# A change to a kernel

A Trainium2 kernel in raw Bass. Each change is traced through the code before it is run; then its result is given, and at the end why.

## The inputs

From the reference program:

~~~python
kernel_name = 'mk_adj_seq_d2_adj_r2_86c053'
~~~

The reference program's inputs, by name, type and shape:

~~~text
x: float32 [4096, 128]
adj: int32 [4096, 4096]
L0_gnn_w_qkv: float32 [128, 384]
L0_gnn_w_proj: float32 [128, 128]
L0_gnn_b_proj: float32 [128]
L0_gnn_w1: float32 [128, 512]
L0_gnn_b1: float32 [512]
L0_gnn_w2: float32 [512, 128]
L0_gnn_b2: float32 [128]
L0_gnn_g1: float32 [128]
L0_gnn_be1: float32 [128]
L0_gnn_g2: float32 [128]
L0_gnn_be2: float32 [128]
L1_gnn_w_qkv: float32 [128, 384]
L1_gnn_w_proj: float32 [128, 128]
L1_gnn_b_proj: float32 [128]
L1_gnn_w1: float32 [128, 512]
L1_gnn_b1: float32 [512]
L1_gnn_w2: float32 [512, 128]
L1_gnn_b2: float32 [128]
L1_gnn_g1: float32 [128]
L1_gnn_be1: float32 [128]
L1_gnn_g2: float32 [128]
L1_gnn_be2: float32 [128]
~~~

## The kernel

This version passes the check below.

~~~python
from contextlib import ExitStack
import concourse.bass as bass
from concourse import mybir
ALU = mybir.AluOpType
ACT = mybir.ActivationFunctionType
AXIS = mybir.AxisListType
F32 = mybir.dt.float32
F32R = mybir.dt.float32r
BF16 = mybir.dt.bfloat16
I32 = mybir.dt.int32
U32 = mybir.dt.uint32
P = 128
N = 4096
HEADS, HD = 8, 16
PAIRS = HEADS // 2
FF = 512
LAYERS = 2
EPS = 1e-5
SCALE = HD ** -0.5
MASKED = -(2.0 ** 100)
FAR = 69.0
LOWEST = -3e38
TILE = 512
NB = N // TILE
NS = TILE // P
MT = N // P
CHUNK = 512
NC = N // CHUNK
KROWS = 3 * HD
BROWS = KROWS + 2
VW = HD + 1
A_BANKS = 3
P_SLOTS = 4
Q_SLOTS = 3
M_SLOTS = 6
N_SLOTS = 8
ADJ_SLOTS = 4
LAG = 2
LEAD = 16
PASSES = NB * 2
UNITS = NS * NC * 4
JOBS, JOB_AT = [], {}
def _turn(p):
    for pair in (p % 2 * 2, p % 2 * 2 + 1):
        JOB_AT["turn", p // 2, pair] = len(JOBS)
        JOBS.append(("turn", p, 0, 0, pair))
for _p in range(PASSES):
    for _u in range(UNITS):
        if _p > 0 and _u == 4:
            _turn(_p - 1)
        _q, _mb, _j = _u // (4 * NC), _u // 4 % NC, _u % 4
        JOB_AT["score", _p, _q, _mb, _j] = len(JOBS)
        JOBS.append(("score", _p, _q, _mb, _j))
_turn(PASSES - 1)
NJ = len(JOBS)
FIRST_JOBS = UNITS + 2 + LEAD
STEPS = PASSES * MT
def jobs_before(t):
    p, r = t // MT, t % MT
    return min(FIRST_JOBS + p * (UNITS + 2) + 4 * r + min(r, 2), NJ)
def step_of_job(j):
    return (j - FIRST_JOBS) * MT / (UNITS + 2)
def visit_jobs(v):
    p, q, mb = v // (NS * NC), v // NC % NS, v % NC
    return JOB_AT["score", p, q, mb, 0], JOB_AT["score", p, q, mb, 3]
C_QK, C_V, C_PROJ, C_W1, C_W2 = 0, 1024, 1152, 1280, 1792
C_BP, C_B2, C_G1, C_BE1, C_G2, C_BE2, C_B1 = 2304, 2432, 2560, 2561, 2562, 2563, 2564
WCOLS = 2568
S_Q, S_K, S_ONES = 0, 1, 2
def gnn_kernel(nc, x, adj, adj_t, weights, signs, ident, ident_f, out):
    ctx = ExitStack()
    with ctx:
        def sb(name, shape, dt):
            return ctx.enter_context(nc.sbuf_tensor(name, shape, dt))
        def sem(name):
            return ctx.enter_context(nc.semaphore(name))
        q_dram = nc.dram_tensor("q_dram", (NB, P, PAIRS, TILE), F32, kind="Internal").ap()
        m01_dram = nc.dram_tensor("m01_dram", (NB * MT, P, TILE), I32, kind="Internal").ap()
        mn_dram = nc.dram_tensor("mn_dram", (NB * NS * NC, P, CHUNK), BF16, kind="Internal").ap()
        mt_dram = nc.dram_tensor("mt_dram", (NB * MT, P, TILE), BF16, kind="Internal").ap()
        o_dram = nc.dram_tensor("attn_dram", (NB, P, 2, TILE), F32, kind="Internal").ap()
        idb = sb("idb", [P, P], BF16)
        idf = sb("idf", [P, P], F32)
        sgn = sb("sgn", [P, 4], F32)
        minus_half = sb("minus_half", [P, NS], F32)
        far = sb("far", [P, 1], F32)
        wts = sb("wts", [P, WCOLS], F32)
        k_t = sb("k_t", [P, PAIRS, N], F32R)
        q_t = sb("q_t", [P, Q_SLOTS, PAIRS, TILE], F32R)
        v_sb = sb("v_sb", [P, MT * HEADS * VW + 16], F32)
        v_rows = v_sb[:, 0:MT * HEADS * VW].rearrange("p (t h d) -> p t h d", t=MT, d=VW)
        adj_in = sb("adj_in", [P, ADJ_SLOTS, CHUNK], I32)
        mask01 = sb("mask01", [P, M_SLOTS, TILE], I32)
        mask_n = sb("mask_n", [P, N_SLOTS, CHUNK], BF16)
        spill = sb("spill", [P, A_BANKS, TILE], BF16)
        pmax = sb("pmax", [P, 2, NS * 4, NC], F32)
        neg = sb("neg", [P, NS * 4], F32)
        neg_hi = sb("neg_hi", [P, NS * 4], F32)
        stage = sb("stage", [P, NS * 2, P], F32)
        o_sb = sb("o_sb", [P, 2, TILE], F32)
        arena = sb("arena", [P, P_SLOTS * 4 * TILE + MT * TILE // 2], F32)
        p_buf = arena[:, 0:P_SLOTS * 4 * TILE].rearrange("p (s j c) -> p s j c", s=P_SLOTS, j=4)
        mask_t = arena[:, P_SLOTS * 4 * TILE:].bitcast(BF16).rearrange("p (s c) -> p s c", s=MT)
        at = [0]
        def carve(cols):
            a = arena[:, at[0]:at[0] + cols]
            at[0] += cols
            return a
        xt = carve(2 * NS * P).rearrange("p (s t c) -> p s t c", s=2, t=NS)
        xn = carve(2 * NS * P).rearrange("p (s t c) -> p s t c", s=2, t=NS)
        xn_t = carve(2 * TILE).rearrange("p (s c) -> p s c", s=2)
        stats = carve(NS * 6).rearrange("p (t c) -> p t c", t=NS)
        mv = carve(2 * NS * 2).rearrange("p (s t c) -> p s t c", s=2, t=NS)
        ve = carve(NS)
        rstd = carve(2 * NS).rearrange("p (s t) -> p s t", s=2)
        shared = at[0]
        t1 = carve(4 * TILE).rearrange("p (s c) -> p s c", s=4)
        q_out = carve(2 * PAIRS * TILE).rearrange("p (s i c) -> p s i c", s=2, i=PAIRS)
        at[0] = shared
        o_in = carve(2 * TILE).rearrange("p (a c) -> p a c", a=2)
        rsum = carve(NS * HEADS)
        attn = carve(NS * P)
        attn_t = carve(TILE)
        x2 = carve(NS * P)
        x2_b = carve(2 * NS * P).rearrange("p (s c) -> p s c", s=2)
        x3 = carve(NS * P)
        g_t = carve(4 * TILE).rearrange("p (f c) -> p f c", f=4)
        PS = ctx.enter_context(nc.psum_tensor("PS", [P, 8, TILE], F32))
        ps_b, ps_o, ps_a = PS[:, 0:4, :], PS[:, 4, :], PS[:, 5:8, :]
        loaded, w_here, x_copied, set_up, phase_end = (
            sem("loaded"), sem("w_here"), sem("x_copied"), sem("set_up"), sem("phase_end"))
        x_loaded = [sem("x_loaded_0"), sem("x_loaded_1")]
        var_ready, rstd_ready = sem("var_ready"), sem("rstd_ready")
        xn_ready, xn_turned, xn_kept = sem("xn_ready"), sem("xn_turned"), sem("xn_kept")
        qk_ready, t1_ready, qk_kept, v_ready, v_kept = (
            sem("qk_ready"), sem("t1_ready"), sem("qk_kept"), sem("v_ready"), sem("v_kept"))
        q_stored = [sem("q_stored_0"), sem("q_stored_1")]
        q_loaded = [sem(f"q_loaded_{i}") for i in range(Q_SLOTS)]
        adj_loaded = [sem(f"adj_loaded_{i}") for i in range(ADJ_SLOTS)]
        mn_stored = [sem(f"mn_stored_{i}") for i in range(N_SLOTS)]
        mn_loaded = [sem(f"mn_loaded_{i}") for i in range(N_SLOTS)]
        adjt_loaded = [sem(f"adjt_loaded_{i}") for i in range(M_SLOTS)]
        n_made, mask01_made, t_made, p_masked = sem("n_made"), sem("mask01_made"), sem("t_made"), sem("p_masked")
        m01_stored, mt_stored = [sem(f"m01_stored_{i}") for i in range(M_SLOTS)], sem("mt_stored")
        mt_loaded = [sem(f"mt_loaded_{i}") for i in range(4)]
        a_scored, a_done, neg_ready = sem("a_scored"), sem("a_done"), sem("neg_ready")
        half_added = sem("half_added")
        b_scored, b_exped, pv_done, o_kept = sem("b_scored"), sem("b_exped"), sem("pv_done"), sem("o_kept")
        o_stored = [sem("o_stored_0"), sem("o_stored_1")]
        o_loaded, o_turned, attn_ready = sem("o_loaded"), sem("o_turned"), sem("attn_ready")
        attn_turned, attn_kept, proj_ready, proj_taken = (
            sem("attn_turned"), sem("attn_kept"), sem("proj_ready"), sem("proj_taken"))
        hid_ready, gelu_done, ff_ready, x3_ready, out_stored = (
            sem("hid_ready"), sem("gelu_done"), sem("ff_ready"), sem("x3_ready"), sem("out_stored"))
        def phase_barrier(eng, n):
            eng.drain().then_inc(phase_end, 1)
            eng.wait_ge(phase_end, 5 * n)
        NV = PASSES * NS * NC
        def visit_step(v):
            return step_of_job(visit_jobs(v)[0])
        def tile_of(v):
            return v // (2 * NS * NC) * NS * NC + v % (NS * NC)
        def rows_made(L, v):
            return L == 0 and v // (NS * NC) % 2 == 0
        ROWS_MADE = [sum(rows_made(0, u) for u in range(v)) for v in range(NV + 1)]
        def rows_loads(L, v):
            before = sum(not rows_made(l, u) for l in range(L) for u in range(v % N_SLOTS, NV, N_SLOTS))
            return before + sum(not rows_made(L, u) for u in range(v % N_SLOTS, v + 1, N_SLOTS))
        def rows_stores(v):
            return sum(rows_made(0, u) for u in range(v % N_SLOTS, v + 1, N_SLOTS))
        def pooled(L, t):
            return L > 0 or t // MT % 2 == 1 or t % 2 == 1
        def made(L, t):
            return L == 0 and t // MT % 2 == 0
        POOLED = [[sum(pooled(L, u) for u in range(t)) for t in range(STEPS + 1)] for L in range(LAYERS)]
        MADE = [sum(made(0, u) for u in range(t)) for t in range(STEPS + 1)]
        def masked_before(L, t):
            return sum(POOLED[l][STEPS] for l in range(L)) + POOLED[L][t]
        def fills(L, t):
            return sum(len(range(t % M_SLOTS, STEPS, M_SLOTS)) for _ in range(L)) + t // M_SLOTS + 1
        def stores(t):
            return sum(made(0, u) for u in range(t % M_SLOTS, t + 1, M_SLOTS))
        NTT = NB * MT
        block = ctx.enter_context(nc.Block())
        @block.sync
        def _(sp):
            sp.dma_start(out.rearrange("(a b) c -> a (b c)", a=P), x.rearrange("(a b) c -> a (b c)", a=P)).then_inc(x_copied, 16)
            def x_rows(g):
                return out[g * TILE:(g + 1) * TILE, :].rearrange("(t p) c -> p t c", p=P)
            def load_adj(v):
                m, i = ROWS_MADE[v], tile_of(v)
                if m >= ADJ_SLOTS:
                    sp.wait_ge(n_made, m - ADJ_SLOTS + 1)
                sp.dma_start(adj_in[:, m % ADJ_SLOTS, :],
                             adj[i // NC * P:(i // NC + 1) * P, i % NC * CHUNK:(i % NC + 1) * CHUNK]
                             ).then_inc(adj_loaded[m % ADJ_SLOTS], 16)
            def store_rows(v):
                slot = v % N_SLOTS
                sp.wait_ge(n_made, ROWS_MADE[v + 1])
                sp.dma_start(mn_dram[tile_of(v)], mask_n[:, slot, :]).then_inc(mn_stored[slot], 16)
            def load_rows(L, v):
                slot, u = v % N_SLOTS, v - N_SLOTS
                if u >= 0:
                    sp.wait_ge(a_done, L * NJ + visit_jobs(u)[1] + 1)
                    if rows_made(L, u):
                        sp.wait_ge(mn_stored[slot], rows_stores(u) * 16)
                if L == 0:
                    u = v - NS * NC
                    sp.wait_ge(mn_stored[u % N_SLOTS], rows_stores(u) * 16)
                sp.dma_start(mask_n[:, slot, :], mn_dram[tile_of(v)]).then_inc(mn_loaded[slot], 16)
            def load_t(L, t):
                nb, s, slot = t // (2 * MT), t % MT, t % M_SLOTS
                if t >= M_SLOTS:
                    sp.wait_ge(p_masked, masked_before(L, t - M_SLOTS + 1))
                    if made(L, t - M_SLOTS):
                        sp.wait_ge(t_made, MADE[t - M_SLOTS + 1])
                        sp.wait_ge(m01_stored[slot], stores(t - M_SLOTS) * 16)
                if made(L, t):
                    src = adj_t[s * P:(s + 1) * P, nb * TILE:(nb + 1) * TILE]
                else:
                    if L == 0:
                        sp.wait_ge(m01_stored[(t - MT) % M_SLOTS], stores(t - MT) * 16)
                    src = m01_dram[nb * MT + s]
                sp.dma_start(mask01[:, slot, :], src).then_inc(adjt_loaded[slot], 16)
            def store_masks(t):
                nb, s, slot = t // (2 * MT), t % MT, t % M_SLOTS
                sp.wait_ge(mask01_made, MADE[t + 1])
                sp.dma_start(m01_dram[nb * MT + s], mask01[:, slot, :]).then_inc(m01_stored[slot], 16)
                sp.wait_ge(t_made, MADE[t + 1])
                sp.dma_start(mt_dram[nb * MT + s], mask_t[:, s, :]).then_inc(mt_stored, 16)
            def load_added(L, i):
                nb, s = i // MT, i % MT
                if i >= 4:
                    sp.wait_ge(mt_loaded[i % 4], i // 4 * 16)
                if nb > 0:
                    sp.wait_ge(b_scored, L * 2 * STEPS + 2 * ((nb - 1) * 2 * MT + MT + s) + 2)
                sp.dma_start(mask_t[:, s, :], mt_dram[i]).then_inc(mt_loaded[i % 4], 16)
            def load_q(L, nb):
                if nb >= Q_SLOTS:
                    sp.wait_ge(b_scored, L * 2 * STEPS + (nb - Q_SLOTS + 1) * 4 * MT)
                slot = (L * NB + nb) % Q_SLOTS
                sp.dma_start(q_t[:, slot].rearrange("p i c -> p (i c)").bitcast(F32),
                             q_dram[nb].rearrange("p i c -> p (i c)")).then_inc(q_loaded[slot], 16)
            def store_o(L, i):
                gi = L * 2 * NB + i
                sp.wait_ge(o_kept, gi + 1)
                sp.dma_start(o_dram[i // 2, :, i % 2, :], o_sb[:, gi % 2, :]).then_inc(o_stored[gi % 2], 16)
            for L in range(LAYERS):
                if L > 0:
                    sp.wait_ge(ff_ready, L * NB)
                sp.dma_start(wts[:], weights[L]).then_inc(w_here, 16)
                if L == 0:
                    sp.wait_ge(x_copied, 16)
                for g in range(NB + 2):
                    gi, gx = L * NB + g, 2 * L * NB + g
                    if g < NB:
                        if gx >= 2:
                            sp.wait_ge(xn_ready, gx - 1)
                        sp.dma_start(xt[:, gx % 2], x_rows(g)).then_inc(x_loaded[gx % 2], 16)
                    if g >= 2:
                        sp.wait_ge(qk_kept, (gi - 2) * 2 * PAIRS + PAIRS)
                        sp.dma_start(q_dram[g - 2].rearrange("p i c -> p (i c)"),
                                     q_out[:, g % 2].rearrange("p i c -> p (i c)")).then_inc(q_stored[g % 2], 16)
                sp.wait_ge(q_stored[0], (L + 1) * NB // 2 * 16)
                sp.wait_ge(q_stored[1], (L + 1) * NB // 2 * 16)
                phase_barrier(sp, 3 * L + 1)
                order = [(visit_step(v) - N_SLOTS + 1.6, "r", v) for v in range(NV) if not rows_made(L, v)]
                order += [(visit_step(v) - 6.5, "a", v) for v in range(NV) if rows_made(L, v)]
                order += [(visit_step(v) - 1.8, "w", v) for v in range(NV) if rows_made(L, v)]
                order += [(t - M_SLOTS + 2.2, "t", t) for t in range(STEPS)]
                if L == 0:
                    order += [(t - 1, "s", t) for t in range(STEPS) if made(L, t)]
                else:
                    order += [(i // MT * 2 * MT + i % MT - 8, "m", i) for i in range(NTT)]
                for nb in range(NB):
                    order.append((step_of_job(JOB_AT["score", 2 * nb, 0, 0, 0]) - 12, "q", nb))
                for i in range(2 * NB):
                    order.append(((i + 1) * MT + 4, "o", i))
                for _, kind, i in sorted(order):
                    if kind == "r":
                        load_rows(L, i)
                    if kind == "a":
                        load_adj(i)
                    if kind == "w":
                        store_rows(i)
                    if kind == "t":
                        load_t(L, i)
                    if kind == "s":
                        store_masks(i)
                    if kind == "m":
                        load_added(L, i)
                    if kind == "q":
                        load_q(L, i)
                    if kind == "o":
                        store_o(L, i)
                sp.wait_ge(o_stored[0], (L + 1) * NB * 16)
                sp.wait_ge(o_stored[1], (L + 1) * NB * 16)
                if L == 0:
                    for slot in range(N_SLOTS):
                        sp.wait_ge(mn_stored[slot], sum(rows_made(0, v) for v in range(slot, NV, N_SLOTS)) * 16)
                    sp.wait_ge(mt_stored, NTT * 16)
                    for slot in range(M_SLOTS):
                        sp.wait_ge(m01_stored[slot], sum(made(0, u) for u in range(slot, STEPS, M_SLOTS)) * 16)
                phase_barrier(sp, 3 * L + 2)
                for g in range(NB + 3):
                    gi, gx = L * NB + g, (2 * L + 1) * NB + g
                    if g < NB:
                        if gi >= 1:
                            sp.wait_ge(o_turned, gi)
                        sp.dma_start(o_in, o_dram[g]).then_inc(o_loaded, 16)
                        sp.wait_ge(xn_ready, gx - 1)
                        sp.dma_start(xt[:, gx % 2], x_rows(g)).then_inc(x_loaded[gx % 2], 16)
                    if g >= 3:
                        sp.wait_ge(x3_ready, gi - 2)
                        sp.dma_start(x_rows(g - 3), x3.rearrange("p (t c) -> p t c", t=NS)).then_inc(out_stored, 16)
                sp.wait_ge(out_stored, (L + 1) * NB * 16)
                phase_barrier(sp, 3 * L + 3)
        @block.tensor
        def _(pe):
            pe.wait_ge(set_up, 2)
            added = [0]
            def turn_normed(gx):
                pe.wait_ge(xn_ready, gx + 1)
                if gx >= 2:
                    pe.wait_ge(xn_kept, gx - 1)
                for t in range(NS):
                    mm = pe.transpose(PS[:, gx % 2, t * P:(t + 1) * P], xn[:, gx % 2, t, :], idf[:])
                mm.then_inc(xn_turned, 1)
            def project_group(gi, gx):
                pe.wait_ge(xn_kept, gx + 1)
                for i in range(2 * PAIRS):
                    k = gi * 2 * PAIRS + i
                    if k >= 4:
                        pe.wait_ge(qk_kept, k - 3)
                    pe.matmul(PS[:, 2 + i % 4, :], wts[:, C_QK + i * P:C_QK + (i + 1) * P], xn_t[:, gx % 2, :],
                              start=True, stop=True).then_inc(qk_ready, 1)
                if gi >= 2:
                    pe.wait_ge(v_kept, gi - 1)
                for t in range(NS):
                    mm = pe.matmul(PS[:, 6 + gi % 2, t * P:(t + 1) * P], xn_t[:, gx % 2, t * P:(t + 1) * P],
                                   wts[:, C_V:C_PROJ], start=True, stop=True)
                mm.then_inc(v_ready, 1)
            def project(L):
                turn_normed(2 * L * NB)
                for g in range(NB):
                    gi, gx = L * NB + g, 2 * L * NB + g
                    if g + 1 < NB:
                        turn_normed(gx + 1)
                    project_group(gi, gx)
            def a_job(L, j):
                kind, p, q, mb, i = JOBS[j]
                base, gb = L * NJ, L * NB + p // 2
                bank = ps_a[:, j % A_BANKS, :]
                if j >= A_BANKS:
                    pe.wait_ge(a_done, base + j - A_BANKS + 1)
                if kind == "score":
                    if p % 2 == 0 and q == 0 and mb == 0 and i == 0:
                        pe.wait_ge(q_loaded[gb % Q_SLOTS], (gb // Q_SLOTS + 1) * 16)
                    pair, r0 = p % 2 * 2 + i // 2, 64 * (i % 2)
                    pe.matmul(bank, q_t[r0:r0 + KROWS, gb % Q_SLOTS, pair, q * P:(q + 1) * P],
                              k_t[r0:r0 + KROWS, pair, mb * TILE:(mb + 1) * TILE], start=True, stop=True).then_inc(a_scored, 1)
                else:
                    if i % 2 == 0:
                        pe.wait_ge(neg_ready, L * PASSES + p + 1)
                    for t in range(NS):
                        mm = pe.transpose(bank[:, t * P:(t + 1) * P], stage[:, t * 2 + i % 2, :], idf[:])
                    mm.then_inc(a_scored, 1)
            def gather_v(L, t):
                quad, s = t // MT % 2, t % MT
                pe.wait_ge(b_exped, L * 2 * STEPS + 2 * t + 2)
                if pooled(L, t):
                    pe.wait_ge(p_masked, masked_before(L, t + 1))
                if s == 0:
                    done = L * 2 * NB + t // MT
                    if done > 0:
                        pe.wait_ge(o_kept, done)
                for j in range(4):
                    h = 4 * quad + j
                    mm = pe.matmul(ps_o[32 * j:32 * j + 32, :], v_sb[:, (s * HEADS + h) * VW:(s * HEADS + h) * VW + 32],
                                   p_buf[:, t % P_SLOTS, j, :], start=s == 0, stop=s == MT - 1, skip_group_check=True)
                mm.then_inc(pv_done, 1)
            def score_b(L, t, j):
                nb, quad, s = t // (2 * MT), t // MT % 2, t % MT
                r0, pair = 64 * (j % 2), 2 * quad + j // 2
                return pe.matmul(ps_b[:, j, :], k_t[r0:r0 + BROWS, pair, s * P:(s + 1) * P],
                                 q_t[r0:r0 + BROWS, (L * NB + nb) % Q_SLOTS, pair, :],
                                 start=True, stop=j >= 2 and pooled(L, t))
            def add_mask(s, j, part):
                r0 = 64 * part
                return pe.matmul(ps_b[:, j, :], idb[r0:r0 + 64, :], mask_t[r0:r0 + 64, s, :],
                                 start=False, stop=part != j % 2)
            def b_step(L, t):
                nb, quad, s = t // (2 * MT), t // MT % 2, t % MT
                jobs = range(jobs_before(t), jobs_before(t + 1))
                for j in jobs[:2]:
                    a_job(L, j)
                if L == 0:
                    pe.wait_ge(t_made, nb * MT + s + 1)
                else:
                    pe.wait_ge(mt_loaded[s % 4], (nb * MT + s) // 4 * 16 + 16)
                if t > 0:
                    pe.wait_ge(b_exped, L * 2 * STEPS + 2 * t - 1)
                if s == 0:
                    pe.wait_ge(a_done, L * NJ + JOB_AT["turn", nb, 2 * quad + 1] + 1)
                score_b(L, t, 0), score_b(L, t, 1)
                if len(jobs) >= 4:
                    add_mask(s, 0, 0), add_mask(s, 1, 1).then_inc(half_added, 1)
                    added[0] += 1
                    if t > 0:
                        pe.wait_ge(b_exped, L * 2 * STEPS + 2 * t)
                    score_b(L, t, 2), score_b(L, t, 3)
                    pe.wait_ge(half_added, added[0])
                    if pooled(L, t):
                        add_mask(s, 1, 0), add_mask(s, 0, 1).then_inc(b_scored, 2)
                        for j in jobs[2:]:
                            a_job(L, j)
                    else:
                        add_mask(s, 1, 0), add_mask(s, 0, 1).then_inc(b_scored, 1)
                        add_mask(s, 2, 0), add_mask(s, 3, 1).then_inc(half_added, 1)
                        added[0] += 1
                        for j in jobs[2:]:
                            a_job(L, j)
                        pe.wait_ge(half_added, added[0])
                        add_mask(s, 3, 0), add_mask(s, 2, 1).then_inc(b_scored, 1)
                else:
                    for j in range(2):
                        mm = pe.matmul(ps_b[:, j, :], idb[:], mask_t[:, s, :], start=False, stop=True)
                    mm.then_inc(b_scored, 1)
                    for j in jobs[2:]:
                        a_job(L, j)
                    if t > 0:
                        pe.wait_ge(b_exped, L * 2 * STEPS + 2 * t)
                    score_b(L, t, 2)
                    mm = score_b(L, t, 3)
                    if not pooled(L, t):
                        for j in range(2, 4):
                            mm = pe.matmul(ps_b[:, j, :], idb[:], mask_t[:, s, :], start=False, stop=True)
                    mm.then_inc(b_scored, 1)
                if t >= LAG:
                    gather_v(L, t - LAG)
            def attend(L):
                for j in range(FIRST_JOBS):
                    a_job(L, j)
                for t in range(STEPS):
                    b_step(L, t)
                for t in range(STEPS - LAG, STEPS):
                    gather_v(L, t)
            def turn_o(gi):
                pe.wait_ge(o_loaded, (gi + 1) * 16)
                if gi > 0:
                    pe.wait_ge(attn_kept, gi)
                    pe.wait_ge(proj_taken, gi)
                for t in range(NS):
                    for half in range(2):
                        i = 2 * t + half
                        mm = pe.transpose(PS[:, 1 + i // 4, (i % 4) * P:(i % 4 + 1) * P],
                                          o_in[:, half, t * P:(t + 1) * P], idf[:])
                mm.then_inc(o_turned, 1)
            def turn_attn(gi):
                pe.wait_ge(attn_ready, gi + 1)
                for t in range(NS):
                    mm = pe.transpose(PS[:, 1, t * P:(t + 1) * P], attn[:, t * P:(t + 1) * P], idf[:])
                mm.then_inc(attn_turned, 1)
            def project_attn(gi):
                pe.wait_ge(attn_kept, gi + 1)
                for t in range(NS):
                    mm = pe.matmul(PS[:, 2, t * P:(t + 1) * P], attn_t[:, t * P:(t + 1) * P],
                                   wts[:, C_PROJ:C_W1], start=True, stop=True)
                mm.then_inc(proj_ready, 1)
            def turn_normed_2(gx):
                pe.wait_ge(xn_ready, gx + 1)
                pe.wait_ge(xn_kept, gx)
                for t in range(NS):
                    mm = pe.transpose(PS[:, 0, t * P:(t + 1) * P], xn[:, gx % 2, t, :], idf[:])
                mm.then_inc(xn_turned, 1)
            def hidden(gi, gx, f):
                if f == 0:
                    pe.wait_ge(xn_kept, gx + 1)
                if gi > 0:
                    pe.wait_ge(gelu_done, gi * 4 - 3 + f)
                pe.matmul(PS[:, 4 + f, :], wts[:, C_W1 + f * P:C_W1 + (f + 1) * P], xn_t[:, gx % 2, :],
                          start=True, stop=True).then_inc(hid_ready, 1)
            def second_layer(gi, half):
                if half == 0:
                    pe.wait_ge(gelu_done, gi * 4 + 4)
                    if gi > 0:
                        pe.wait_ge(x3_ready, gi)
                for t in (2 * half, 2 * half + 1):
                    for f in range(4):
                        mm = pe.matmul(PS[:, 3, t * P:(t + 1) * P], g_t[:, f, t * P:(t + 1) * P],
                                       wts[:, C_W2 + f * P:C_W2 + (f + 1) * P], start=f == 0, stop=f == 3)
                if half == 1:
                    mm.then_inc(ff_ready, 1)
            def feed_forward(L):
                gi0, gx0 = L * NB, (2 * L + 1) * NB
                for g in range(2):
                    turn_o(gi0 + g)
                    turn_attn(gi0 + g)
                    project_attn(gi0 + g)
                turn_normed_2(gx0)
                for g in range(NB):
                    for f in range(4):
                        hidden(gi0 + g, gx0 + g, f)
                    if g + 2 < NB:
                        turn_o(gi0 + g + 2)
                    if g + 1 < NB:
                        turn_normed_2(gx0 + g + 1)
                    second_layer(gi0 + g, 0)
                    if g + 2 < NB:
                        turn_attn(gi0 + g + 2)
                    second_layer(gi0 + g, 1)
                    if g + 2 < NB:
                        project_attn(gi0 + g + 2)
            for L in range(LAYERS):
                pe.wait_ge(w_here, 16 * (L + 1))
                project(L)
                phase_barrier(pe, 3 * L + 1)
                attend(L)
                phase_barrier(pe, 3 * L + 2)
                feed_forward(L)
                phase_barrier(pe, 3 * L + 3)
        @block.scalar
        def _(act):
            act.dma_start(idb[:], ident).then_inc(loaded, 16)
            act.dma_start(idf[:], ident_f).then_inc(loaded, 16)
            act.dma_start(sgn[:], signs).then_inc(loaded, 16)
            act.wait_ge(loaded, 48)
            act.drain().then_inc(set_up, 1)
            def keep_normed(gx, bank, scale_col, bias_col):
                act.wait_ge(xn_turned, gx + 1)
                nc.scalar.activation(xn_t[:, gx % 2, :], PS[:, bank, :], ACT.Identity, bias=wts[:, bias_col:bias_col + 1],
                                     scale=wts[:, scale_col:scale_col + 1]).then_inc(xn_kept, 1)
            def round_qk(gi):
                for i in range(2 * PAIRS):
                    k = gi * 2 * PAIRS + i
                    act.wait_ge(qk_ready, k + 1)
                    if k >= 4:
                        act.wait_ge(qk_kept, k - 3)
                    dst = t1[:, i % 4, :].bitcast(F32R)
                    if i < PAIRS:
                        nc.scalar.activation(dst, PS[:, 2 + i % 4, :], ACT.Copy).then_inc(t1_ready, 1)
                    else:
                        nc.scalar.activation(dst, PS[:, 2 + i % 4, :], ACT.Identity, bias=sgn[:, S_ONES:S_ONES + 1],
                                             scale=1.0).then_inc(t1_ready, 1)
            def keep_v(gi, g):
                act.wait_ge(v_ready, gi + 1)
                nc.scalar.activation(
                    v_rows[:, g * NS:(g + 1) * NS, :, 0:HD],
                    PS[:, 6 + gi % 2, :].rearrange("p (t h d) -> p t h d", t=NS, d=HD), ACT.Copy).then_inc(v_kept, 1)
            def project(L):
                keep_normed(2 * L * NB, 0, C_G1, C_BE1)
                for g in range(NB):
                    gi, gx = L * NB + g, 2 * L * NB + g
                    if g + 1 < NB:
                        if g >= 1:
                            act.wait_ge(v_ready, gi)
                        keep_normed(gx + 1, (gx + 1) % 2, C_G1, C_BE1)
                    round_qk(gi)
                    keep_v(gi, g)
            def exp_pair(L, t, half):
                k = L * 2 * STEPS + 2 * t + half
                act.wait_ge(b_scored, k + 1)
                if half == 0 and t >= P_SLOTS:
                    act.wait_ge(pv_done, L * STEPS + t - P_SLOTS + 1)
                nc.scalar.activation(p_buf[:, t % P_SLOTS, 2 * half:2 * half + 2, :], ps_b[:, 2 * half:2 * half + 2, :],
                                     ACT.Exp, scale=SCALE).then_inc(b_exped, 1)
            def keep_o(L, i):
                gi = L * 2 * NB + i
                act.wait_ge(pv_done, L * STEPS + (i + 1) * MT)
                if gi >= 2:
                    act.wait_ge(o_stored[gi % 2], gi // 2 * 16)
                nc.scalar.copy(o_sb[:, gi % 2, :], ps_o[:, :]).then_inc(o_kept, 1)
            def mask_rows(v):
                m, slot, u = ROWS_MADE[v], v % N_SLOTS, v - N_SLOTS
                act.wait_ge(adj_loaded[m % ADJ_SLOTS], (m // ADJ_SLOTS + 1) * 16)
                if u >= 0:
                    act.wait_ge(a_done, visit_jobs(u)[1] + 1)
                    if rows_made(0, u):
                        act.wait_ge(mn_stored[slot], rows_stores(u) * 16)
                nc.scalar.activation(mask_n[:, slot, :], adj_in[:, m % ADJ_SLOTS, :].bitcast(U32), ACT.Exp,
                                     bias=far[:], scale=MASKED).then_inc(n_made, 1)
            def attend(L):
                visits = [v for v in range(NV) if rows_made(L, v)]
                made = 0
                while made < len(visits) and visit_step(visits[made]) < 3:
                    mask_rows(visits[made])
                    made += 1
                for t in range(STEPS):
                    exp_pair(L, t, 0)
                    if t > LAG and t % MT == LAG:
                        keep_o(L, t // MT - 1)
                    exp_pair(L, t, 1)
                    while made < len(visits) and visit_step(visits[made]) - 3 < t + 1:
                        mask_rows(visits[made])
                        made += 1
                keep_o(L, 2 * NB - 1)
            def keep_attn(gi):
                act.wait_ge(attn_turned, gi + 1)
                if gi > 0:
                    act.wait_ge(proj_ready, gi)
                nc.scalar.copy(attn_t, PS[:, 1, :]).then_inc(attn_kept, 1)
            def gelu(gi, f):
                if f == 0 and gi > 0:
                    act.wait_ge(ff_ready, gi)
                act.wait_ge(hid_ready, gi * 4 + f + 1)
                nc.scalar.activation(g_t[:, f, :], PS[:, 4 + f, :], ACT.Gelu_apprx_tanh,
                                     bias=wts[:, C_B1 + f:C_B1 + f + 1]).then_inc(gelu_done, 1)
            def feed_forward(L):
                gi0, gx0 = L * NB, (2 * L + 1) * NB
                keep_attn(gi0)
                keep_attn(gi0 + 1)
                keep_normed(gx0, 0, C_G2, C_BE2)
                for g in range(NB):
                    for f in range(4):
                        gelu(gi0 + g, f)
                    if g + 1 < NB:
                        keep_normed(gx0 + g + 1, 0, C_G2, C_BE2)
                    if g + 2 < NB:
                        keep_attn(gi0 + g + 2)
            for L in range(LAYERS):
                act.wait_ge(w_here, 16 * (L + 1))
                project(L)
                phase_barrier(act, 3 * L + 1)
                attend(L)
                phase_barrier(act, 3 * L + 2)
                feed_forward(L)
                phase_barrier(act, 3 * L + 3)
        @block.vector
        def _(dve):
            dve.memset(minus_half[:], -0.5)
            dve.memset(stage[:], 0.0)
            dve.memset(far[:], FAR)
            dve.memset(v_sb[:], 0.0)
            dve.drain()
            dve.memset(v_rows[:, :, :, HD:VW], 1.0)
            dve.drain().then_inc(set_up, 1)
            def norm_stats(src, gx):
                for t in range(NS):
                    dve.bn_stats(stats[:, t, :], src[:, t, :])
                dve.drain()
                for t in range(NS):
                    last = dve.bn_aggr(mv[:, gx % 2, t, :], stats[:, t, :])
                last.then_inc(var_ready, 1)
                dve.drain()
            def norm_rows(src, gx):
                dve.wait_ge(rstd_ready, gx + 1)
                if gx >= 2:
                    dve.wait_ge(xn_turned, gx - 1)
                for t in range(NS):
                    last = dve.tensor_scalar(xn[:, gx % 2, t, :], src[:, t, :], mv[:, gx % 2, t, 0:1],
                                             rstd[:, gx % 2, t:t + 1], ALU.subtract, ALU.mult)
                last.then_inc(xn_ready, 1)
            def split_qk(gi, g):
                for i in range(2 * PAIRS):
                    k = gi * 2 * PAIRS + i
                    dve.wait_ge(t1_ready, k + 1)
                    if i < PAIRS:
                        if i == 0 and gi >= 2:
                            dve.wait_ge(q_stored[g % 2], gi // 2 * 16)
                        dst, col = q_out[:, g % 2, i, :].bitcast(F32R), S_Q
                    else:
                        dst, col = k_t[:, i - PAIRS, g * TILE:(g + 1) * TILE], S_K
                    dve.scalar_tensor_tensor(dst, t1[:, i % 4, :], sgn[:, col:col + 1], PS[:, 2 + i % 4, :],
                                             ALU.mult, ALU.add).then_inc(qk_kept, 1)
            def project(L):
                gx0 = 2 * L * NB
                dve.wait_ge(x_loaded[gx0 % 2], (gx0 // 2 + 1) * 16)
                norm_stats(xt[:, gx0 % 2], gx0)
                for g in range(NB):
                    gi, gx = L * NB + g, gx0 + g
                    norm_rows(xt[:, gx % 2], gx)
                    if g + 1 < NB:
                        dve.wait_ge(x_loaded[(gx + 1) % 2], ((gx + 1) // 2 + 1) * 16)
                        norm_stats(xt[:, (gx + 1) % 2], gx + 1)
                    if g >= 1:
                        split_qk(gi - 1, g - 1)
                split_qk(L * NB + NB - 1, NB - 1)
            def take_max(L, j):
                _, p, q, mb, i = JOBS[j]
                v = (p * NS + q) * NC + mb
                if i == 0:
                    if rows_made(L, v):
                        dve.wait_ge(n_made, ROWS_MADE[v + 1])
                    else:
                        dve.wait_ge(mn_loaded[v % N_SLOTS], rows_loads(L, v) * 16)
                dve.wait_ge(a_scored, L * NJ + j + 1)
                dve.tensor_tensor_reduce(spill[:, j % A_BANKS, :], ps_a[:, j % A_BANKS, :], mask_n[:, v % N_SLOTS, :],
                                         1.0, LOWEST, ALU.subtract, ALU.max,
                                         pmax[:, p % 2, q * 4 + i, mb:mb + 1]).then_inc(a_done, 1)
            def split_neg(p):
                dve.drain()
                dve.tensor_reduce(neg[:], pmax[:, p % 2], AXIS.X, ALU.max, negate=True)
                dve.drain()
                dve.tensor_copy(neg_hi[:].bitcast(F32R), neg[:])
                dve.drain()
                rows = stage[:].rearrange("p g (a c) -> p g a c", a=2)
                hi, lo = rows[:, :, :, KROWS:KROWS + 1], rows[:, :, :, KROWS + 1:KROWS + 2]
                dve.tensor_copy(hi, neg_hi[:].rearrange("p (g a c) -> p g a c", a=2, c=1))
                dve.tensor_tensor(lo, neg[:].rearrange("p (g a c) -> p g a c", a=2, c=1),
                                  neg_hi[:].rearrange("p (g a c) -> p g a c", a=2, c=1), ALU.subtract)
                dve.drain().then_inc(neg_ready, 1)
            def add_neg(L, j):
                _, p, _, _, pair = JOBS[j]
                dve.wait_ge(a_scored, L * NJ + j + 1)
                rows = q_t[:, (L * NB + p // 2) % Q_SLOTS, pair, :]
                dve.tensor_tensor(rows, ps_a[:, j % A_BANKS, :], rows.bitcast(F32), ALU.add).then_inc(a_done, 1)
            def attend(L):
                for j in range(NJ):
                    if JOBS[j][0] == "score":
                        take_max(L, j)
                        if JOBS[j][2:] == (NS - 1, NC - 1, 3):
                            split_neg(JOBS[j][1])
                    else:
                        add_neg(L, j)
            x2v = x2.rearrange("p (t c) -> p t c", t=NS)
            def row_bias(col):
                return wts[:, col:col + P].rearrange("p (a c) -> p a c", a=1).broadcast_to([P, NS, P])
            def normalise(gi):
                dve.wait_ge(o_turned, gi + 1)
                rows = PS[:, 1:3, :].rearrange("p b (g d) -> p (b g) d", d=32)
                sums = rsum.rearrange("p (g d) -> p g d", d=1)
                dve.reciprocal(sums, rows[:, :, HD:HD + 1])
                dve.drain()
                if gi > 0:
                    dve.wait_ge(attn_turned, gi)
                dve.tensor_tensor(attn.rearrange("p (g d) -> p g d", d=HD), rows[:, :, 0:HD],
                                  sums.broadcast_to([P, NS * HEADS, HD]), ALU.mult).then_inc(attn_ready, 1)
            def add_attention(gi, gx):
                dve.wait_ge(x_loaded[gx % 2], (gx // 2 + 1) * 16)
                dve.tensor_tensor(x2v, xt[:, gx % 2], row_bias(C_BP), ALU.add)
                dve.drain()
                dve.wait_ge(proj_ready, gi + 1)
                dve.tensor_tensor(x2, PS[:, 2, :], x2, ALU.add).then_inc(proj_taken, 1)
                dve.drain()
                norm_stats(x2v, gx)
                norm_rows(x2v, gx)
                dve.tensor_tensor(x2_b[:, gi % 2, :].rearrange("p (t c) -> p t c", t=NS), x2v, row_bias(C_B2), ALU.add)
                dve.drain()
            def add_ff(gi):
                dve.wait_ge(ff_ready, gi + 1)
                if gi > 0:
                    dve.wait_ge(out_stored, gi * 16)
                dve.tensor_tensor(x3, PS[:, 3, :], x2_b[:, gi % 2, :], ALU.add).then_inc(x3_ready, 1)
                dve.drain()
            def feed_forward(L):
                gi0, gx0 = L * NB, (2 * L + 1) * NB
                for g in range(2):
                    normalise(gi0 + g)
                    add_attention(gi0 + g, gx0 + g)
                for g in range(NB):
                    if g + 2 < NB:
                        normalise(gi0 + g + 2)
                    add_ff(gi0 + g)
                    if g + 2 < NB:
                        add_attention(gi0 + g + 2, gx0 + g + 2)
            for L in range(LAYERS):
                dve.wait_ge(w_here, 16 * (L + 1))
                project(L)
                phase_barrier(dve, 3 * L + 1)
                attend(L)
                phase_barrier(dve, 3 * L + 2)
                feed_forward(L)
                phase_barrier(dve, 3 * L + 3)
        @block.gpsimd
        def _(pool):
            pool.wait_ge(set_up, 2)
            def rstds(gx0):
                for g in range(NB):
                    gx = gx0 + g
                    pool.wait_ge(var_ready, gx + 1)
                    pool.tensor_scalar(ve, mv[:, gx % 2, :, 1], EPS, None, ALU.add)
                    pool.drain()
                    if gx >= 2:
                        pool.wait_ge(xn_ready, gx - 1)
                    pool.tensor_tensor(rstd[:, gx % 2, :], ve, minus_half[:], ALU.pow).then_inc(rstd_ready, 1)
                    pool.drain()
            def make_masks(t):
                nb, s, slot = t // (2 * MT), t % MT, t % M_SLOTS
                m = mask01[:, slot, :]
                pool.wait_ge(adjt_loaded[slot], fills(0, t) * 16)
                pool.tensor_scalar(m, m.bitcast(U32), 1.0, 0.0, ALU.min, ALU.max).then_inc(mask01_made, 1)
                if nb > 0:
                    pool.wait_ge(b_scored, 2 * (t - MT) + 2)
                    if s == 0:
                        pool.wait_ge(mt_stored, nb * MT * 16)
                pool.wait_ge(mask01_made, MADE[t + 1])
                pool.tensor_scalar(mask_t[:, s, :], m, -MASKED, MASKED, ALU.mult, ALU.add).then_inc(t_made, 1)
            def mask_pair(L, t):
                pool.wait_ge(b_exped, L * 2 * STEPS + 2 * t + 2)
                if made(L, t):
                    pool.wait_ge(mask01_made, MADE[t + 1])
                else:
                    pool.wait_ge(adjt_loaded[t % M_SLOTS], fills(L, t) * 16)
                p = p_buf[:, t % P_SLOTS, 2:4, :].bitcast(I32)
                m = mask01[:, t % M_SLOTS, :].rearrange("p (a c) -> p a c", a=1).broadcast_to([P, 2, TILE])
                pool.tensor_tensor(p, p, m, ALU.mult).then_inc(p_masked, 1)
            def masks(L):
                for t in range(-2, STEPS):
                    if t + 2 < STEPS and made(L, t + 2):
                        make_masks(t + 2)
                    if t >= 0 and pooled(L, t):
                        mask_pair(L, t)
            for L in range(LAYERS):
                rstds(2 * L * NB)
                phase_barrier(pool, 3 * L + 1)
                masks(L)
                phase_barrier(pool, 3 * L + 2)
                rstds((2 * L + 1) * NB)
                phase_barrier(pool, 3 * L + 3)
def kernel(**inputs):
    import numpy as np
    import ml_dtypes
    import concourse.bacc as bacc
    from concourse.bass_utils import run_bass_kernel_spmd
    nc = bacc.Bacc("TRN2", target_bir_lowering=False, num_devices=1, dynamic_dma_scratch_size=1024)
    arrays, aps = {}, {}
    def give(name, a):
        a = np.ascontiguousarray(a)
        arrays[f"in_{name}"] = a
        aps[name] = nc.dram_tensor(f"in_{name}", a.shape, mybir.dt.from_np(a.dtype), kind="ExternalInput").ap()
        return aps[name]
    give("x", inputs["x"])
    give("adj", inputs["adj"])
    give("adj_t", np.asarray(inputs["adj"]).T)
    def packed(l):
        w = {n: np.asarray(inputs[f"L{l}_gnn_{n}"]) for n in (
            "w_qkv", "w_proj", "b_proj", "w1", "b1", "w2", "b2", "g1", "be1", "g2", "be2")}
        a = np.zeros((P, WCOLS), np.float32)
        for i in range(2 * PAIRS):
            for hh in range(2):
                first = i // PAIRS * P + (2 * (i % PAIRS) + hh) * HD
                for part in range(3):
                    at = C_QK + i * P + hh * 64 + part * HD
                    a[:, at:at + HD] = w["w_qkv"][:, first:first + HD]
        a[:, C_V:C_PROJ] = w["w_qkv"][:, 2 * P:3 * P]
        a[:, C_PROJ:C_W1] = w["w_proj"]
        a[:, C_W1:C_W2] = w["w1"]
        a[:, C_W2:C_BP] = w["w2"].reshape(4, P, P).transpose(1, 0, 2).reshape(P, FF)
        a[:, C_BP:C_B2] = w["b_proj"][None, :]
        a[:, C_B2:C_G1] = w["b2"][None, :]
        for col, n in ((C_G1, "g1"), (C_BE1, "be1"), (C_G2, "g2"), (C_BE2, "be2")):
            a[:, col] = w[n]
        a[:, C_B1:C_B1 + 4] = w["b1"].reshape(4, P).T
        return a
    weights = [give(f"weights_{l}", packed(l)) for l in range(LAYERS)]
    signs = np.zeros((2, 64, 4), np.float32)
    signs[:, 2 * HD:3 * HD, S_Q] = -1.0
    signs[:, HD:2 * HD, S_K] = -1.0
    signs[:, KROWS:BROWS, S_K] = 1.0
    signs[:, KROWS:BROWS, S_ONES] = 1.0
    sgn = give("signs", signs.reshape(P, 4))
    ident = give("ident", np.eye(P, dtype=ml_dtypes.bfloat16))
    ident_f = give("ident_f", np.eye(P, dtype=np.float32))
    out = nc.dram_tensor("out_dram", (N, P), F32, kind="ExternalOutput").ap()
    gnn_kernel(nc, aps["x"], aps["adj"], aps["adj_t"], weights, sgn, ident, ident_f, out)
    r = run_bass_kernel_spmd(nc, [arrays], core_ids=[0])
    return r.results[0]["out_dram"]
~~~

## The check

Each version is built for the chip and then run in the instruction-level simulator with its race detector on. The run must end, and the outputs must be finite and agree with the reference within bounds. A version can fail by a data race, a semaphore race, a deadlock, NaN or inf, wrong values, a read of memory that it has not written, or a refusal by the build. The simulator fills memory that was never written with NaN and refuses most reads of bytes that still belong to an earlier tile.

## Change 1, to the kernel above

~~~diff
--- before.py
+++ after.py
@@ -169,7 +169,7 @@
         def rows_stores(v):
             return sum(rows_made(0, u) for u in range(v % N_SLOTS, v + 1, N_SLOTS))
         def pooled(L, t):
-            return L > 0 or t // MT % 2 == 1 or t % 2 == 1
+            return L > 0 or t // MT % 2 == 1 or t % 4 > 0
         def made(L, t):
             return L == 0 and t // MT % 2 == 0
         POOLED = [[sum(pooled(L, u) for u in range(t)) for t in range(STEPS + 1)] for L in range(LAYERS)]
@@ -579,20 +579,34 @@
                         act.wait_ge(mn_stored[slot], rows_stores(u) * 16)
                 nc.scalar.activation(mask_n[:, slot, :], adj_in[:, m % ADJ_SLOTS, :].bitcast(U32), ACT.Exp,
                                      bias=far[:], scale=MASKED).then_inc(n_made, 1)
+            def mask_keys(t):
+                nb, s, slot = t // (2 * MT), t % MT, t % M_SLOTS
+                act.wait_ge(mask01_made, MADE[t + 1])
+                if nb > 0:
+                    act.wait_ge(b_scored, 2 * (t - MT) + 2)
+                    if s == 0:
+                        act.wait_ge(mt_stored, nb * MT * 16)
+                nc.scalar.activation(mask_t[:, s, :], mask01[:, slot, :].bitcast(U32), ACT.Exp,
+                                     bias=far[:], scale=MASKED).then_inc(t_made, 1)
             def attend(L):
                 visits = [v for v in range(NV) if rows_made(L, v)]
-                made = 0
-                while made < len(visits) and visit_step(visits[made]) < 3:
-                    mask_rows(visits[made])
-                    made += 1
+                at = 0
+                while at < len(visits) and visit_step(visits[at]) < 3:
+                    mask_rows(visits[at])
+                    at += 1
+                for t in range(2):
+                    if made(L, t):
+                        mask_keys(t)
                 for t in range(STEPS):
                     exp_pair(L, t, 0)
                     if t > LAG and t % MT == LAG:
                         keep_o(L, t // MT - 1)
                     exp_pair(L, t, 1)
-                    while made < len(visits) and visit_step(visits[made]) - 3 < t + 1:
-                        mask_rows(visits[made])
-                        made += 1
+                    if t + 2 < STEPS and made(L, t + 2):
+                        mask_keys(t + 2)
+                    while at < len(visits) and visit_step(visits[at]) - 3 < t + 1:
+                        mask_rows(visits[at])
+                        at += 1
                 keep_o(L, 2 * NB - 1)
             def keep_attn(gi):
                 act.wait_ge(attn_turned, gi + 1)
@@ -775,16 +789,10 @@
                     pool.tensor_tensor(rstd[:, gx % 2, :], ve, minus_half[:], ALU.pow).then_inc(rstd_ready, 1)
                     pool.drain()
             def make_masks(t):
-                nb, s, slot = t // (2 * MT), t % MT, t % M_SLOTS
+                slot = t % M_SLOTS
                 m = mask01[:, slot, :]
                 pool.wait_ge(adjt_loaded[slot], fills(0, t) * 16)
                 pool.tensor_scalar(m, m.bitcast(U32), 1.0, 0.0, ALU.min, ALU.max).then_inc(mask01_made, 1)
-                if nb > 0:
-                    pool.wait_ge(b_scored, 2 * (t - MT) + 2)
-                    if s == 0:
-                        pool.wait_ge(mt_stored, nb * MT * 16)
-                pool.wait_ge(mask01_made, MADE[t + 1])
-                pool.tensor_scalar(mask_t[:, s, :], m, -MASKED, MASKED, ALU.mult, ALU.add).then_inc(t_made, 1)
             def mask_pair(L, t):
                 pool.wait_ge(b_exped, L * 2 * STEPS + 2 * t + 2)
                 if made(L, t):
@@ -849,7 +857,7 @@
     signs[:, KROWS:BROWS, S_K] = 1.0
     signs[:, KROWS:BROWS, S_ONES] = 1.0
     sgn = give("signs", signs.reshape(P, 4))
-    ident = give("ident", np.eye(P, dtype=ml_dtypes.bfloat16))
+    ident = give("ident", -np.eye(P, dtype=ml_dtypes.bfloat16))
     ident_f = give("ident_f", np.eye(P, dtype=np.float32))
     out = nc.dram_tensor("out_dram", (N, P), F32, kind="ExternalOutput").ap()
     gnn_kernel(nc, aps["x"], aps["adj"], aps["adj_t"], weights, sgn, ident, ident_f, out)
~~~

### Trace

1. Hunks in order.
 - `pooled`: quad-0 steps of layer 0 are pooled when `t % 4 > 0`, formerly on odd t. It feeds `POOLED`, `p_masked` counts, `score_b` stop flags, and the second `add_mask` pair.
 - Scalar: new `mask_keys(t)` reads `mask01` slot t%6, writes `mask_t[:, s]`, increments `t_made`. In `attend` the counter is renamed `at`, and `mask_keys` is called for 0, 1 and then t+2.
 - Pool: `make_masks` loses the `mask_t` write, the `b_scored`, `mt_stored` and `mask01_made` waits, and the `t_made` increment.
 - Host: `ident` becomes `-np.eye`, loaded into `idb`.

2. Values. Formerly `mask_t` was -2^100·m·(-1) - 2^100: 0 for an edge, -2^100 otherwise, with a positive identity. Now it is exp(69 - 2^100·m). With m=1 this is 0; with m=0 it is about 9.25e29, finite in bf16. The negative identity adds -9.25e29 or zero to the score. After SCALE 0.25 the exponent is hugely negative, so Exp gives 0. Off-diagonal entries are -0.0 times finite numbers, so no NaN arises.

3. Does anything else use `idb` with the old sign? Its uses are `add_mask` and the two `idb[:]` matmuls in the else branch of `b_step`; all transposes take `idf`. Layer 1 loads `mt_dram`, filled by `store_masks` from the new positive `mask_t`, and adds it through the same negative `idb`. The signs agree in both layers.

4. Operand legality. `mask01[...].bitcast(U32)` into a bf16 SBUF output, with `bias=far[:]` and `scale=MASKED`, has the same form as `mask_rows`, which takes int32 bits viewed as U32. Shapes are [128,512] on both sides. `far` is written by Vector before the first phase barrier, which Scalar passes before `attend`. No PSUM or partition question appears.

5. Names. Formerly the local `made = 0` hid the function `made`; the rename to `at` removes that, so `made(L, t)` reaches the function. The local `at` hides the outer carving list only inside `attend`, which does not carve. With L=1 `made` is false and `mask_keys` is never called.

6. Is the new Scalar read of `mask01` ordered after Pool's in-place clamp? `act.wait_ge(mask01_made, MADE[t + 1])`: t=0 waits 1, t=31 waits 32, t=64 waits 33, all incremented by the clamp itself in Pool order. Before the slot is refilled, `load_t(t+6)` waits `t_made >= MADE[t+1]`, now incremented by the Scalar read, plus `m01_stored` and `p_masked`. For t=6: t_made 1, m01_stored[0] 16, and masked_before(0,1)=0 as step 0 is unpooled. For t=8, slot 2: t_made 3, p_masked 2 (steps 1 and 2). The refill race is closed.

7. Overwrite of `mask_t`. The waits removed from Pool: `b_scored`, `mt_stored`, `mask01_made`. All three stand in `mask_keys`. For t=64, s=0: b_scored 2·32+2=66, meaning step 32 (the slot's last reader, quad 1) is scored; step 32, pooled, raises by 2 only on its last `add_mask`. mt_stored is waited at 512, all 32 stores of group 0; the 33rd store itself needs t_made 33, so no later increment can fill that count. For s>0 the same Scalar queue has already waited for all stores. Arena overlap with projection tiles is separated by the phase barrier.

8. Readers of `mask_t`: PE waits `t_made >= nb*MT+s+1`, which equals MADE[t+1] in quad 0; quad-1 steps wait on the same count, already reached. The SP store waits t_made too. All increments now come from one engine in order.

9. Deadlock at the start? Scalar first runs `mask_rows` for all 32 pass-0 visits; these need adjacency loads, row stores, and `a_done` from the first 146 jobs, none needing `t_made`. SP reaches `load_t(0)` at key -3.8, after the "w" of visit 31 at about -7.2. Pool's t=-2 and -1 clamp steps 0 and 1, then `mask_keys(0)` releases PE step 0.

10. Deadlock in the middle? Scalar at step t runs `mask_keys(t+2)` after both exponentials. It needs Pool's clamp of t+2, issued before `mask_pair(t)` and after `mask_pair(t-1)`, whose b_exped count is already met. The clamp needs `load_t(t+2)`, key t-1.8, which waits on p_masked through step t-4 and t_made of t-4. SP items ahead of it include `store_masks(u)` with u-1 < t-1.8, thus u ≤ t-1, whose `mask_keys` ran at Scalar step t-3. Nothing there waits on the current step.

11. Could SP, held in `store_masks(t)` at key t-1 until Scalar ends step t-2, starve that step? By then `load_t` through t+2 is issued (key t-1.8), and row loads for visits up to about step t+5.4. "a" items at key K wait for a visit four earlier, made by Scalar by the end of a step below about K-0.4; that step's `mask_keys` needs a load with key at least 2 lower than K. The cycle does not form. PE step t+2 waits t_made from Scalar step t, and Scalar step t+1 needs PE step t+1 only.

12. Pass boundary: Scalar at t=62 waits mt_stored 512; the store of step 31 was issued near key 30. `keep_o` runs at t%32==2 and is not behind a later item.

13. New pooling pattern. Step 2, formerly unpooled, now has `score_b(...,2/3)` with stop true, one `b_scored` +2, and `mask_pair(2)`. `gather_v` waits `p_masked` 2 (steps 1, 2). All use the same `pooled`. Jobs run out at pass 14, r=28: step r=28 is unpooled and r=30 is now pooled, both in the else branch, which handles either case through `if not pooled`. `p_buf` reuse waits pv_done, after p_masked.

14. Could more pooled steps overflow before the multiply? Exp of unmasked scores in banks 2 and 3 already runs for every odd step and all quad 1; the same columns and row maxima apply, and the integer multiply by 0 clears the bits. An infinity would depend on drawn data, with nothing in the lines pointing to it.

15. Weighing. No order, count or value fault appears. The riskiest new access is Scalar's read of `mask01` against the refill, closed by `sp.wait_ge(t_made, MADE[t - M_SLOTS + 1])`; next is the `mask_t` overwrite, closed by the moved waits. The forecast is a pass, the remaining risk being a queue stall.

Verdict before the run: it passes the check (chance of passing: 92 in 100).

### Result

The version passed the check. It also gave the right result on a Trainium2 chip.

## Why change 1 passed

A near version deadlocked:

~~~text
DeadlockException: Deadlock detected!
simulate(): machine quiescent with 54 timeline(s) still parked — deadlock:
  core 0 I-36402: parked on SemWait { wait: SyncWait { sync_type: semaphore, id: 149, ant_name: Some("mask01_made"), wait_mode: sem_ge_imm, wait_value: Some(1), wait_reg: None }, receive_overhead_ns: 8 }
  core 0 I-44046: parked on SemWait { wait: SyncWait { sync_type: semaphore, id: 148, ant_name: Some("n_made"), wait_mode: sem_ge_imm, wait_value: Some(1), wait_reg: None }, receive_overhead_ns: 11 }
[cut]
~~~

From that version to this one:

~~~diff
--- before.py
+++ after.py
@@ -590,7 +590,4 @@
                                      bias=far[:], scale=MASKED).then_inc(t_made, 1)
             def attend(L):
-                for t in range(2):
-                    if made(L, t):
-                        mask_keys(t)
                 visits = [v for v in range(NV) if rows_made(L, v)]
                 at = 0
@@ -598,4 +595,7 @@
                     mask_rows(visits[at])
                     at += 1
+                for t in range(2):
+                    if made(L, t):
+                        mask_keys(t)
                 for t in range(STEPS):
                     exp_pair(L, t, 0)
~~~

The easiest place to break is the start of layer 0, where Scalar now makes both the row masks and the key masks. `mask_keys(0)` waits `mask01_made` for `MADE[1]` = 1. Pool's clamp needs `adjt_loaded`, so `load_t(0, 0)`, which sits at key -3.8 in SP's sorted order. Ahead of it stand every pass-0 `load_adj` and `store_rows` (that of visit 31 at about -7.2), and these, except the first four loads, wait on `n_made`, which only `mask_rows` raises. In this version the loop `while at < len(visits) and visit_step(visits[at]) < 3:` makes all 32 pass-0 rows before `mask_keys` is first called, so SP reaches `load_t`.

The near version put `mask_keys` ahead of that loop. Its message shows one wait on `mask01_made` for 1, likely Scalar in `mask_keys(0)`, and one on `n_made` for 1. The second is likely SP in `load_adj(4)`, where `m - ADJ_SLOTS + 1` is 1, or Vector in the first `take_max`; the message names no engine. The cycle is Scalar, Pool, SP, Scalar.

The deciding rule comes from the code: each engine meets its waits in program order, so Scalar must not wait for work whose load SP issues only behind a wait on something that Scalar makes later. Later steps hold because `mask_keys(t + 2)` needs a load at key t - 1.8, and the waits removed from Pool stand in `mask_keys`.

The trace in hindsight. The forecast was right. Step 9 decided it: `mask_rows` for the 32 visits runs first, and `load_t(0)` at -3.8 follows the store of visit 31 at about -7.2. That is exactly the order the near version reversed. Recounted: `b_scored` 66, `mt_stored` 512, `t_made` 1 and 3 for the refills at steps 6 and 8, and jobs running out at pass 14, r=28 all agree with the code. The result settles step 14's doubt about an infinity from unmasked scores for the check's inputs, and the risk of a queue stall that step 15 left open, in the simulator and in the chip run.

To carry over. When a producer is moved to an engine that already makes another buffer, compare the order of the two on that engine with the order in which the DMA queue feeding them issues its loads and stores, starting with the first trips before the steady loop.
